# A change to a kernel

A Trainium2 kernel in raw Bass. Each change is traced through the code before it is run; then its result is given, and at the end why.

## The inputs

From the reference program:

~~~python
kernel_name = 'mk_sandwich_d1_jaxref_r8_d59c61'
~~~

The reference program's inputs, by name, type and shape:

~~~text
L0_attn_inputs: float32 [2, 1024, 128]
L0_attn_ln1_g: float32 [128]
L0_attn_ln1_b: float32 [128]
L0_attn_Wq: float32 [128, 16, 8]
L0_attn_Wk: float32 [128, 16, 8]
L0_attn_Wv: float32 [128, 16, 8]
L0_attn_Whq: float32 [16, 8, 32]
L0_attn_Whk: float32 [16, 8, 32]
L0_attn_Wo: float32 [16, 8, 128]
L0_attn_ln2_g: float32 [128]
L0_attn_ln2_b: float32 [128]
L0_attn_W1: float32 [128, 512]
L0_attn_b1: float32 [512]
L0_attn_W2: float32 [512, 128]
L0_attn_b2: float32 [128]
L0_ffn_ln1_w: float32 [4, 128]
L0_ffn_ln2_w: float32 [4, 128]
L0_ffn_wq: float32 [4, 128, 1024]
L0_ffn_wk: float32 [4, 128, 256]
L0_ffn_wv: float32 [4, 128, 256]
L0_ffn_wo: float32 [4, 1024, 128]
L0_ffn_wr: float32 [4, 128, 8]
L0_ffn_wg: float32 [4, 8, 128, 256]
L0_ffn_wu: float32 [4, 8, 128, 256]
L0_ffn_wd: float32 [4, 8, 256, 128]
~~~

## The kernel

This version passes the check below. Parts that the changes do not touch are left out, as marked.

~~~python
from contextlib import ExitStack
import numpy as np
import concourse.bass as bass
from concourse import mybir
F32 = mybir.dt.float32
F32R = mybir.dt.float32r
BF16 = mybir.dt.bfloat16
ALU = mybir.AluOpType
ACT = mybir.ActivationFunctionType
AX = mybir.AxisListType
P = 128
B, SEQ, D = 2, 1024, 128
TPB = SEQ // P
NT = B * TPB
H1, F1, NB, MLP = 16, 8, 32, 512
HG = 4
NG1 = H1 // HG
MCH = MLP // P
CLUSTER = 0.1
L, NH, NKV, HD, FF, E = 4, 16, 4, 64, 256, 8
GQ = NH // NKV
WE = 2 * FF + 2 * D
TRI = [t * (t + 1) // 2 for t in range(TPB + 1)]
NEG = -1.0e9
CH = 512
NCH = SEQ // CH
TPC = TPB // NCH
HEADS = NKV * B
WG = GQ * HD + 2 * HD
def max_pieces(t):
    keys = (t + 1) * P
    return [(h, k0, min(k0 + CH, keys)) for h in range(GQ) for k0 in range(0, keys, CH)]
PIECES = [sum(len(max_pieces(i)) for i in range(t)) for t in range(TPB + 1)]
N_MAX2 = PIECES[TPB]
N_MAXED = N_MAX2 + 1
def chunk_maxima(n, c):
    return [("M", n, t, m) for t in range(c * TPC, (c + 1) * TPC) for m in range(len(max_pieces(t)))]
def projections(n, c):
    return [("P", n, c, u) for u in range(3)]
EARLY = projections(0, 0) + [("W", j) for j in range(TPB // 2)] + projections(0, 1) + chunk_maxima(0, 0) + [("J", 0, 0)]
MAIN = chunk_maxima(0, 1) + [("J", 0, 1)] + projections(1, 0) + [("W", j) for j in range(TPB // 2, TPB)] + projections(1, 1)
for head in range(1, HEADS):
    for half in range(NCH):
        MAIN += chunk_maxima(head, half) + [("J", head, half)] + (projections(head + 1, half) if head + 1 < HEADS else [])
N_PAIR = MAIN.index(("J", 0, 1)) + 1
BANK = {item: 6 + i % 2 for i, item in enumerate(EARLY)}
# ... lines 47 to 51 left out
UNITS = B * E * 4
EXPERTS = L * B * E
NORMS = 4 * L
def unit(n):
    return n // UNITS, n // (UNITS // B) % B, n // 4 % E, n // 2 % 2, n % 2
STEPS = [(t, kt) for t in range(TPB) for kt in range(t + 1)]
# ... lines 58 to 60 left out
    for key, (_, after) in plan.items():
# ... lines 62 to 64 left out
    def seen(a, engine):
        if a[0] == engine or "land" in (a[0], engine):
            return end[a]
        return end[a] + handover + late * (a[0] == "tensor")
    def arrive(key):
        ready[key] = max([0] + [seen(a, key[0]) for a in plan[key][1]])
    def start(key):
        if key[0] == "land":
            return ready[key]
        before = order["tensor"][-1][0] if order["tensor"] else "S"
        turn = key[0] == "tensor" and (key[1][0] in narrow) != (before in narrow)
        return max(ready[key], free.get(key[0], 0) + switch * turn)
# ... lines 77 to 92 left out
    def stage(engine, name, cost, *after):
        plan[engine, name] = (cost, [a for a in after if a])
# ... lines 95 to 124 left out
CLUSTER_PREPARE = cluster_order(False, True)
CLUSTER_BOTH = cluster_order(True, True)
CLUSTER_ATTEND = cluster_order(True, False)
def network_order():
    plan, last = {}, {}
    def stage(engine, name, cost, *after):
        kind = engine, name[0]
        plan[engine, name] = (cost, [a for a in after if a] + ([last[kind]] if kind in last and engine != "land" else []))
        last[kind] = engine, name
    def ring(l, item):
        free = BEFORE[item]
        if free:
            return [reader(l, free)]
        q = 4 * l
        if BANK[item] >= 4:
            q, h = q + (BANK[item] < 6), BANK[item] % 2
            return [("scalar", ("Nh", q, h)), ("vector", ("Nl", q, h))]
        return [("vector", ("Hf", UNITS * l - 1))] if l else []
    def reader(l, item):
        return ("scalar" if item[0] in "JW" else "vector", (item[0], l, *item[1:]))
    def norm(q, b, ready, old, banks):
        for h in range(2):
            stage("scalar", ("Ns", q, h), 560, ready, ("tensor", ("T", q - 1, 1)) if q else None)
        stage("vector", ("Nv", q), 1560, ("scalar", ("Ns", q, 1)))
        stage("scalar", ("Nd", q), 1500, ("vector", ("Nv", q)))
        stage("vector", ("Nm", q), 1700, ("scalar", ("Nd", q)))
        for h in range(2):
            stage("tensor", ("T", q, h), 500, ("vector", ("Nm", q)), *banks[h])
            stage("scalar", ("Nh", q, h), 650, ("tensor", ("T", q, h)), *old)
            stage("vector", ("Nl", q, h), 700, ("scalar", ("Nh", q, h)))
    def experts_done(l, b):
        g = B * l + b
        for c in range(2):
            stage("scalar", ("Yc", g, c), 630, ("tensor", ("Y", (g * E + E - 1) * 4 + 2 * c + 1)), ("tensor", ("T", 4 * l + 2 + b, 1)))
            stage("tensor", ("Yt", g, c), 500, ("scalar", ("Yc", g, c)))
            stage("vector", ("Yx", g, c), 700, ("tensor", ("Yt", g, c)))
        stage("vector", ("Nc", 4 * (l + 1) + b), 650, ("vector", ("Yx", g, 1)))
    def weights(l):
        stage("sync", ("Aw", l), 4500, ("vector", ("Nc", 4 * l - 1)) if l else None)
        stage("land", ("Aw", l), 2500, ("sync", ("Aw", l)))
        stage("scalar", ("Wa", l), 2200, ("land", ("Aw", l)), ("tensor", ("G", B * l - 1)) if l else None)
        stage("vector", ("Wb", l), 2600, ("scalar", ("Wa", l)))
    def ring_item(l, item):
# ... lines 168 to 185 left out
            if u < 2:
                stage("gpsimd", ("L", l, n, c, u), 1320, ("scalar", ("H", l, n, c, u)), experts)
                return
            stage("vector", ("K", l, n, c), 900, ("scalar", ("H", l, n, c, u)))
            routed = [("vector", ("Gb", B * l - 1)), ("land", ("Gd", B * l - 1))] if l and n == 0 and c == 0 else []
            stage("sync", ("R", l, n, c), 2500, ("vector", ("P", l, n, c, u)), older and ("gpsimd", ("A", *older, 2)), *routed)
            stage("land", ("R", l, n, c), 3400, ("sync", ("R", l, n, c)))
            stage("sync", ("Q", l, n, c, 0), 2700, ("scalar", ("H", l, n, c, 1)), experts)
            stage("sync", ("Q", l, n, c, 1), 1000, ("gpsimd", ("L", l, n, c, 1)), ("sync", ("Q", l, n, c, 0)))
            stage("land", ("Q", l, n, c), 4000, ("sync", ("Q", l, n, c, 1)))
        elif what == "M":
            t, m = part
            _, k0, k1 = max_pieces(t)[m]
            stage("tensor", ("M", l, n, t, m), max(200, (k1 - k0) / 2.3) + 100 * (k1 == (t + 1) * P), ("land", ("Q", l, n, t // TPC)),
                  ("vector", ("K", l, n, t // TPC)), *turn)
            stage("vector", ("M", l, n, t, m), 150 + 1.04 * (k1 - k0), ("tensor", ("M", l, n, t, m)),
                  ("tensor", ("J", l, n - 1, t // TPC)) if n else None)
        else:
            c = part[0]
            if c:
                stage("vector", ("X", l, n), 180, last["vector", "M"])
            stage("tensor", ("J", l, n, c), 200, ("vector", ("X", l, n)) if c else last["vector", "M"], *turn)
            stage("scalar", ("J", l, n, c), 280, ("tensor", ("J", l, n, c)), ("land", ("J", l, n - 1, c)) if n else None)
            stage("sync", ("J", l, n, c), 560, ("scalar", ("J", l, n, c)))
            stage("land", ("J", l, n, c), 1800, ("sync", ("J", l, n, c)))
    def attended_step(l, g):
        def step(g):
            return (l, g // TRI[TPB], *STEPS[g % TRI[TPB]])
        _, n, t, kt = step(g)
        T = n * TPB + t
        def back(engine, what, k):
            return (engine, (what, *step(g - k))) if g >= k else None
        def tile(engine, what, k):
            return (engine, (what, l, *divmod(T - k, TPB))) if T >= k else None
# ... lines 220 to 236 left out
    def route(l, b):
        g, q = B * l + b, 4 * l + 2 + b
        stage("tensor", ("G", g), 3400, ("vector", ("Nl", q, 1)), *z_free(l, 5 * b + 2))
        stage("vector", ("Ga", g), 800, ("tensor", ("G", g)), ("gpsimd", ("A", l, HEADS - 1, NCH - 1, 2)))
        stage("scalar", ("Ge", g), 1500, ("vector", ("Ga", g)))
        stage("vector", ("Gb", g), 3600, ("scalar", ("Ge", g)), ("tensor", ("Gt", g - 1, 1)) if g else None)
        for h in range(2):
            stage("tensor", ("Gt", g, h), 500, ("vector", ("Gb", g)), *z_free(l, 5 * b + 3 + h))
            stage("scalar", ("Gc", g, h), 630, ("tensor", ("Gt", g, h)), ("land", ("Gd", g - 1)) if g else None)
        stage("sync", ("Gd", g), 600, ("scalar", ("Gc", g, 1)))
        stage("land", ("Gd", g), 3000, ("sync", ("Gd", g)))
    def z_free(l, z):
        if z < 2:
            return [("scalar", ("J", l, HEADS - 1, 1))]
        b, z = divmod(z - 2, 5)
        g, q = B * l + b, 4 * l + 2 + b
        return ([("scalar", ("Nh", q, z)), ("vector", ("Nl", q, z))] if z < 2 else [("vector", ("Ga", g))] if z == 2
                else [("scalar", ("Gc", g, z - 3))])
    def expert_weights(w):
        l = w // (B * E)
        stage("sync", ("Ew", w), 2000, ("gpsimd", ("El", w - 2)) if w > 1 else None,
              ("tensor", ("S", l, HEADS - 1, TPB - 1, TPB - 1)) if w % (B * E) == 1 else None)
        stage("land", ("Ew", w), 2500, ("sync", ("Ew", w)))
        stage("scalar", ("Eh", w), 950, ("land", ("Ew", w)), ("tensor", ("Y", 4 * w - 5)) if w > 1 else None,
              ("tensor", ("S", l, HEADS - 1, TPB - 1, TPB - 1)) if w % (B * E) == 1 else None)
        stage("gpsimd", ("El", w), 1950, ("scalar", ("Eh", w)))
# ... lines 263 to 276 left out
        bank = [("vector", ("O", l, HEADS - 1, TPB - 1))] if b == 0 else [("scalar", ("Gc", g, 1))]
# ... lines 278 to 309 left out
NETWORK = network_order()
def ds(i, n=1):
    return bass.ds(i, n)
class Norm:
    def __init__(self, sem, name, kind, eps, src, out, turned=None):
        self.square = None
        self.kind, self.eps, self.src, self.out, self.turned = kind, eps, src, out, turned
        self.vec, self.act, self.ten = sem(name + "_vec"), sem(name + "_act"), sem(name + "_ten")
        self.centred = 6 if kind == "ln" else 0
        self.var_ready = self.centred + 5
        self.out_ready = self.centred + 10
        self.steps_vec = self.out_ready + (4 if turned else 0)
        self.steps_act = 5
        self.steps_ten = 4 if turned else 0
    def full(self, c):
        return self.out_ready + c + 1
def program(nc, x_in, ln1_g, ln1_b, Wq, Wk, Wv, Whq, Whk, Wo, ln2_g, ln2_b, W1, b1, W2, b2,
            f_ln1, f_ln2, wq, wk, wv, wo, wr, wg, wu, wd, cos_in, sin_in, out):
    with ExitStack() as ctx:
        def sem(name):
            return ctx.enter_context(nc.semaphore(name))
        def sb(name, shape, dt=F32, where=ctx):
            return where.enter_context(nc.sbuf_tensor(name, shape, dt))
        psA = ctx.enter_context(nc.psum_tensor("psA", [P, 6, 512], F32))
        psS, psM = psA[:, 0:4, :], psA[:, 4:6, :]
        psO = [ctx.enter_context(nc.psum_tensor(f"psO{i}", [P, 512], F32)) for i in range(2)]
        psS1, psM1 = psA[:, 0:3, :], psA[:, 3:6, :]
        banks = [psA[:, i, :] for i in range(6)] + [psO[0][:, :], psO[1][:, :]]
# ... lines 338 to 347 left out
        identb = sb("identb", [P, P], BF16)
# ... lines 349 to 407 left out
        maskq = sb("maskq", [P, P], BF16, where=second)
        maskk = sb("maskk", [P, P], BF16, where=second)
        ones64 = sb("ones64", [P, HD], where=second)
        def over(name, shape, dt, *others):
            below, above = ExitStack(), ExitStack()
            tile = sb(name, shape, dt, where=below)
            below.close()
            others = [sb(n, s, d, where=above) for n, s, d in others]
            above.close()
            sb(name + "_held", shape, dt, where=second)
            return [tile] + others
# ... lines 419 to 421 left out
        ks = [sb(f"ks_{b}", [P, 2, SEQ], F32R, where=second) for b in range(B)]
        vv = [outer[:, :, :].rearrange("p t d -> p (t d)").rearrange("p (t n) -> p t n", t=TPB),
              sb("vv_1", [P, TPB, NKV * HD], where=second)]
        mxp = sb("mxp", [P, 2, GQ * TPC], where=second)
        mxq = sb("mxq", [P, NCH, GQ * TPC], where=second)
        mrow2 = [sb(f"mrow2_{c}", [GQ * TPC, P], F32R, where=second) for c in range(NCH)]
# ... lines 428 to 442 left out
        qs1 = [qs1_0, qs1_1]
# ... lines 444 to 450 left out
        routing = nc.dram_tensor("routing_weights", (L * B, E, SEQ), F32, kind="Internal").ap()
        kept = nc.dram_tensor("outer_kept", (P, NT * D), F32, kind="Internal").ap()
# ... lines 453 to 465 left out
        s_qk1, s_ex1, s_pv1 = sem("scores1"), sem("exp1"), sem("pv1")
        s_oc1, s_ot1, s_on1 = sem("out1_copied"), sem("out1_turned"), sem("out1_normed")
        s_a1t, s_a1s, s_wo1, s_wo1x = sem("attn1_turned"), sem("attn1_stored"), sem("wo1_in_psum"), sem("wo1_added")
        s_up1, s_re1, s_dn1, s_dx1 = sem("up1_in_psum"), sem("relu1"), sem("down1_in_psum"), sem("down1_added")
        s_r1, s_r2 = sem("outer1_updated"), sem("outer2_updated")
        s_cs2, s_cs1, s_c2l = sem("constants2_made"), sem("constants1_zeroed"), sem("constants2_loaded")
        s_aw = sem("attention_weights_loaded")
        s_wsh, s_wsl = sem("attention_weights_high"), sem("attention_weights_low")
        s_ksp, s_tb, s_tbs = sem("outer_kept"), sem("tables_turned"), sem("tables_stored")
        s_vp, s_vs = sem("values_in_psum"), sem("values_stored")
        s_pj, s_rp, s_rot = sem("qk2_in_psum"), sem("rope_products"), sem("rope_halves_swapped")
        s_ad, s_hi, s_lo, s_kl, s_dup = sem("roped"), sem("stack2_high"), sem("q_stack2_low"), sem("k_stack2_low"), sem("stacks2_stored")
        s_ms, s_mr, s_jt, s_mc, s_rw = (sem("max2_scores"), sem("max2_taken"), sem("max2_turned"), sem("max2_copied"),
                                        sem("max2_in_stack"))
        s_qk, s_ex, s_su, s_pv = sem("scores2"), sem("exp2"), sem("probabilities_summed"), sem("pv2")
        s_dn, s_rd, s_at, s_wo, s_wx = (sem("denominator_in_psum"), sem("denominator_inverted"),
                                        sem("attention_normed"), sem("wo2_in_psum"), sem("wo2_added"))
        s_nc, s_ns, s_nr, s_nv, s_nd, s_ni, s_nm = (sem("half_clipped"), sem("half_squared"), sem("half_square_sums"), sem("half_variance"),
                                                    sem("half_deviation"), sem("half_deviation_inverted"), sem("half_scaled"))
        s_nt, s_nh, s_nl = sem("half_turned"), sem("x_high"), sem("x_low")
        s_rl, s_rv, s_re = sem("router_logits_in_psum"), sem("router_steps"), sem("router_exp")
        s_ct, s_cth, s_gd = sem("routing_weights_turned"), sem("routing_weights_copied"), sem("routing_weights_in_dram")
        s_qz = sem("q_stack2_zeroed")
        s_ew = [sem(f"expert_weights_loaded_{i}") for i in range(2)]
        s_wb = [sem(f"routing_weights_spread_{i}") for i in range(3)]
        s_eh, s_el = sem("expert_weights_high"), sem("expert_weights_low")
# ... lines 492 to 494 left out
        N_ROUTE = 19
        PV_FREE = 2 * TPB + 2
        N_CS2 = 8 + E + 5
        N_ATTN = HEADS * TRI[TPB]
        def half(t, b):
            return t[:, b * TPB:(b + 1) * TPB, :]
        def clips(q):
            return max(q - 1, 0)
        def norm_vector(v, n, run=0, gain=None, bias=None, start=()):
# ... lines 504 to 507 left out
            def done(ins):
                nonlocal k
                k += 1
                ins.then_inc(n.vec, 1)
            def own():
                v.wait_ge(n.vec, base + k)
# ... lines 514 to 532 left out
            for c in range(4):
                ts = slice(4 * c, 4 * c + 4)
                done(nc.vector.tensor_tensor(n.out[:, ts, :], x[:, ts, :], rstd[:, ts].unsqueeze(2).broadcast_to([P, 4, D]), ALU.mult))
            def whole(c, dst):
                v.wait_ge(n.ten, tbase + c + 1)
                if bias is None:
                    done(nc.vector.tensor_scalar(dst, psM[:, c % 2, :], gain, None, ALU.mult))
                else:
                    done(nc.vector.tensor_scalar(dst, psM[:, c % 2, :], gain, bias, ALU.mult, ALU.add))
# ... lines 542 to 544 left out
        def norm_scalar(a, n, run=0, start=()):
            base, vbase = run * n.steps_act, run * n.steps_vec
            x = n.src
            for s, value in start:
                a.wait_ge(s, value)
            for c in range(4):
                if n.kind == "ln":
                    a.wait_ge(n.vec, vbase + n.centred - 3 + c)
                    x = normed
                nc.scalar.activation(n.square[:, 4 * c:4 * c + 4, :], x[:, 4 * c:4 * c + 4, :], ACT.Square).then_inc(n.act, 1)
            a.wait_ge(n.vec, vbase + n.var_ready)
            nc.scalar.activation(std[:, :], veps[:, :], ACT.Sqrt).then_inc(n.act, 1)
        def norm_tensor(t, n, run=0):
            vbase = run * n.steps_vec
            for c in range(4):
                t.wait_ge(n.vec, vbase + n.out_ready - 3 + c)
                if c >= 2:
                    t.wait_ge(n.vec, vbase + n.full(c - 2))
                for i in range(4):
                    ins = nc.tensor.transpose(psM[:, c % 2, i * P:(i + 1) * P], normed[:, 4 * c + i, :], ident[:, :])
                ins.then_inc(n.ten, 1)
        def z_bank(z):
            return 4 + z % 2
        def expert_bank(b, c):
            return (6 if b == 0 else 4) + c
        def turned_bank(q, h):
            return banks[z_bank(5 * (q % 2) + h) if q // 2 % 2 else expert_bank(q % 2, h)]
        block = ctx.enter_context(nc.Block())
        @block.sync
        def _(sp):
# ... lines 575 to 587 left out
            for m in range(MCH):
                sp.dma_start(b1c[:, m:m + 1], b1[m * P:(m + 1) * P].rearrange("(p a) -> p a", a=1)).then_inc(s_w1, 16)
            sp.dma_start(b2r[:, :], b2.rearrange("(a d) -> a d", a=1).broadcast_to([P, D])).then_inc(s_w1, 16)
            with sp.Fori(0, NG1) as g:
                for b in range(B):
# ... lines 593 to 605 left out
            for what, *i in NETWORK["sync"]:
                if what == "Aw":
                    l = i[0]
                    if l:
                        sp.wait_ge(s_nc, clips(4 * l - 1))
                    sp.dma_start(wst[:, :, 0:GQ * HD], wq[l].rearrange("d (g n) -> d g n", g=NKV)).then_inc(s_aw, 16)
                    for j in range(2):
                        k0 = (GQ + j) * HD
                        sp.dma_start(wst[:, :, k0:k0 + HD], wk[l].rearrange("d (g n) -> d g n", g=NKV)).then_inc(s_aw, 16)
                    sp.dma_start(wvst[:, :], wv[l]).then_inc(s_aw, 16)
                    for q in range(2):
# ... lines 617 to 634 left out
                elif what == "B":
# ... lines 636 to 638 left out
                    if k > 2:
                        sp.wait_ge(s_hw, 2 * (k - 2))
                    sp.dma_start(spread[:, k % 3, :], routing[B * l + b, e:e + 1, c * CH:(c + 1) * CH].broadcast_to([P, CH])).then_inc(s_wb[k % 3], 16)
                else:
                    l, n, c, *part = i
# ... lines 644 to 656 left out
                        for e in range(2):
                            for r in range(2):
                                sp.dma_start(qs1[b][r * HD:(r + 1) * HD, c, e:GQ:2, :].bitcast(F32),
                                             qt[e * HD:(e + 1) * HD, :, :].bitcast(F32)).then_inc(s_dup, 16)
                    elif what == "Q":
                        sp.wait_ge(s_lo, 2 * u + 2)
                        sp.dma_start(qs2[b][HD:P, c, 0:GQ:2, :].bitcast(F32), qs2[b][0:HD, c, 1:GQ:2, :].bitcast(F32)).then_inc(s_dup, 16)
                    elif what == "J":
                        sp.wait_ge(s_mc, u + 1)
                        if l and n == 1:
                            sp.wait_ge(s_qz, NCH * (l - 1) + c + 1)
                        sp.dma_start(qs2[b][0:1, c, :, :].bitcast(F32).rearrange("a h (t n) -> a (h t) n", t=TPC),
                                     mrow2[c][:, :].bitcast(F32)).then_inc(s_rw, 16)
            sp.wait_ge(s_nc, clips(NORMS - 1))
            sp.dma_start(outer[:, :, :].rearrange("p t d -> p (t d)"), kept).then_inc(s_x, 16)
            sp.wait_ge(s_r2, 1)
            sp.dma_start(out.rearrange("b (t p) d -> p (b t) d", p=P), outer[:, :, :]).then_inc(s_out, 16)
            sp.wait_ge(s_out, 16)
        N_GAIN = 16 * (4 + 3)
        N_W1 = 16 * (2 * L + 2 + MCH + 2 * H1)
        N_AW = 16 * 9
        @block.gpsimd
        def _(g_):
            g = nc.gpsimd
            g_.sem_inc(s_su, 4)
# ... lines 682 to 694 left out
            for u in range(2 * NT):
                dst = (qb, kb)[u // NT][:, u % NT, :].rearrange("p (h n) -> p h n", h=H1)
                g_.wait_ge(s_smb, 2 * u + 2)
                g.tensor_tensor(dst, dst, smr[:, u % 2, :].unsqueeze(2).broadcast_to([P, H1, NB]), ALU.mult).then_inc(s_smn, 1)
            g_.wait_ge(s_v32c, 2)
            g_.wait_ge(s_qkv_sb, NT)
# ... lines 701 to 707 left out
            g_.wait_ge(s_r1, 1)
            g.memset(maskq[:, :], 0.0).then_inc(s_cs2, 1)
            g.memset(maskk[:, :], 0.0).then_inc(s_cs2, 1)
            g.memset(ones64[:, :], 1.0).then_inc(s_cs2, 1)
            g.memset(identb[:, :], 0.0).then_inc(s_cs2, 1)
            for b in range(B):
                g.memset(qs2[b][0:HD, :, :, :].bitcast(F32), 0.0).then_inc(s_cs2, 1)
                g.memset(ks[b][0:HD, 1, :].bitcast(F32), 0.0).then_inc(s_cs2, 1)
            for e in range(E):
                g.memset(order[:, e:e + 1], float(E - e)).then_inc(s_cs2, 1)
# ... lines 718 to 724 left out
            for b in range(B):
                g.memset(ks[b][0:1, 1, :].bitcast(F32), 1.0).then_inc(s_cs2, 1)
            for what, *i in NETWORK["gpsimd"]:
                if what == "S":
# ... lines 729 to 747 left out
                elif what == "L":
# ... lines 749 to 751 left out
                    if l and n == 1:
                        g_.wait_ge(s_yd, UNITS * l)
                        if w == 0:
                            g.memset(qs2[1][0:HD, c, 0:GQ:2, :].bitcast(F32), 0.0).then_inc(s_qz, 1)
                    g.tensor_tensor(qs2[n % B][:, c, 2 * w + 1, :], ra[:, w, :], qt[:, w, :], ALU.subtract).then_inc(s_lo, 1)
                elif what == "El":
# ... lines 758 to 765 left out
        def _(a):
# ... lines 767 to 836 left out
            for what, *i in NETWORK["scalar"]:
# ... lines 838 to 859 left out
                elif what == "Nh":
# ... lines 861 to 863 left out
                    if w:
                        a.wait_ge(s_pj, 3 * ((l * HEADS + HEADS - B + b) * NCH + 1) + 3)
                        a.wait_ge(s_vp, NT // 2 * l + 4 * b + 4)
                    elif l:
# ... lines 868 to 870 left out
                elif what == "W":
# ... lines 872 to 874 left out
                    if l:
                        a.wait_ge(s_pv, l * N_ATTN + 4)
                    act(vv[j // 4][:, 2 * (j % 4):2 * (j % 4) + 2, :].rearrange("p t n -> p (t n)"), banks[BANK["W", j]], ACT.Copy).then_inc(s_vs, 1)
                elif what == "S":
                    l, n, t, kt = i
                    k = TRI[t] + kt
                    n_ex = (l * HEADS + n) * TRI[TPB] + k
                    a.wait_ge(s_qk, n_ex + 1)
                    a.wait_ge(s_pv, n_ex + 1)
                    a.wait_ge(s_su, n_ex + 1)
                    act(prob[:, k % 4, :], psS[:, k % 2, :], ACT.Exp, scale=float(HD) ** -0.5).then_inc(s_ex, 1)
                elif what == "J":
                    l, n, c = i
                    u = (l * HEADS + n) * NCH + c
                    a.wait_ge(s_jt, u + 1)
                    if u > 1:
                        a.wait_ge(s_rw, 16 * (u - 1))
                    act(mrow2[c][:, :], banks[BANK["J", n, c]][0:GQ * TPC, 0:P], ACT.Copy, scale=-1.0).then_inc(s_mc, 1)
                elif what == "H":
                    l, n, c, w = i
                    it, b = l * HEADS + n, n % B
                    u, cs = it * NCH + c, slice(c * CH, (c + 1) * CH)
                    if n >= B:
                        a.wait_ge(s_qk, (it - B) * TRI[TPB] + (TRI[TPC] if w < 2 and c == 0 else TRI[TPB]))
                    a.wait_ge(s_ad, 3 * u + w + 1)
                    if w < 2:
                        if u:
                            a.wait_ge(s_dup, 80 * u)
                        act(qt[:, w, :], ra[:, w, :], ACT.Copy).then_inc(s_hi, 1)
                    else:
                        act(ks[b][0:HD, 0, cs], ra[0:HD, 2, :], ACT.Copy).then_inc(s_hi, 1)
                        act(ks[b][HD:P, 1, cs], ra[HD:P, 2, :], ACT.Copy).then_inc(s_hi, 1)
                elif what == "Ge":
                    g = i[0]
                    a.wait_ge(s_rv, N_ROUTE * g + 3)
                    act(rt[:, 0, :, :], rt[:, 0, :, :], ACT.Exp).then_inc(s_re, 1)
                elif what == "Gc":
                    g, h = i
                    a.wait_ge(s_ct, 2 * g + h + 1)
                    if g:
                        a.wait_ge(s_gd, 16 * g)
                    act(wrow[:, h * CH:(h + 1) * CH], banks[z_bank(5 * (g % B) + 3 + h)][0:E, :], ACT.Copy).then_inc(s_cth, 1)
                elif what == "Eh":
                    w = i[0]
# ... lines 919 to 924 left out
                elif what == "Si":
                    n = i[0]
                    a.wait_ge(s_gu, n + 1)
                    if n > 2:
                        a.wait_ge(s_hl, n - 2)
                    act(gate[:, n % 3, :], banks[2 * n % 4], ACT.Silu).then_inc(s_si, 1)
                elif what == "Hh":
                    n = i[0]
# ... lines 933 to 936 left out
                elif what == "Yc":
                    g, c = i
                    a.wait_ge(s_yd, (g * E + E - 1) * 4 + 2 * c + 2)
                    a.wait_ge(s_nt, 2 * (4 * (g // B) + 2 + g % B) + 2)
                    act(nbc[:, c * CH:(c + 1) * CH], banks[expert_bank(g % B, c)], ACT.Copy).then_inc(s_yc, 1)
            norm_scalar(a, n7, 0)
        @block.tensor
        def _(t_):
# ... lines 945 to 952 left out
            for T in range(NT):
# ... lines 954 to 956 left out
                mm(psS[:, T % 4, 0:3 * P], xT[:, T * P:(T + 1) * P], w_qkv[:, :, :].rearrange("p a n -> p (a n)"),
                   start=True, stop=True).then_inc(s_qkv, 1)
            for n in range(8):
                side, c = n // 4, n % 4
# ... lines 961 to 967 left out
            for u in range(2 * NT):
                side, T = u // NT, u % NT
                t_.wait_ge(s_turn_sb, side * 4 + T // 4 + 1)
                if u >= 2:
                    t_.wait_ge(s_sma, 2 * (u - 2) + 2)
                mm(psO[u % 2][:, :], (turned, xT)[side][:, T * P:(T + 1) * P], bd[:, side, :], start=True, stop=True).then_inc(s_lg, 1)
            def heads(order, g, b, g_next, b_next):
                it, it_next = g * B + b, g_next * B + b_next
# ... lines 976 to 1046 left out
            for c in range(4):
                t_.wait_ge(s_a1s, c + 1)
                for i in range(4):
                    T = 4 * c + i
# ... lines 1051 to 1053 left out
            def up1(c):
                t_.wait_ge(n2.vec, n2.full(c))
                for m in range(MCH):
                    n = c * MCH + m
                    if n >= 4:
                        t_.wait_ge(s_re1, n - 3)
                    mm(psS[:, n % 4, :], w_up[:, m * P:(m + 1) * P], xT[:, c * 512:(c + 1) * 512],
                       start=True, stop=True).then_inc(s_up1, 1)
# ... lines 1062 to 1082 left out
            def z_vacant(l, z):
                if z < 2:
                    t_.wait_ge(s_mc, (l + 1) * HEADS * NCH)
                    return
                b, z = divmod(z - 2, 5)
# ... lines 1088 to 1095 left out
            def vacant(l, item):
                before = BEFORE[item]
                if before is None:
                    if BANK[item] >= 4:
                        q = 4 * l + (BANK[item] < 6)
                        t_.wait_ge(s_nh, 2 * q + BANK[item] % 2 + 1)
                        t_.wait_ge(s_nl, 2 * q + BANK[item] % 2 + 1)
                    elif l:
                        t_.wait_ge(s_si, UNITS * l)
                        t_.wait_ge(s_hf, UNITS * l)
                    return
                what, n, *part = before
                it = l * HEADS + n
                if what == "W":
                    t_.wait_ge(s_vs, NT // 2 * l + n + 1)
                elif what == "P":
                    t_.wait_ge(s_rp, 2 * (3 * (it * NCH + part[0]) + part[1] + 1))
                elif what == "M":
                    t_.wait_ge(s_mr, it * N_MAXED + PIECES[part[0]] + part[1] + 1)
                else:
                    t_.wait_ge(s_mc, it * NCH + part[0] + 1)
            def project(l, n, c, w):
                g, b = n // B, n % B
                xs = slice(b * SEQ + c * CH, b * SEQ + (c + 1) * CH)
                ws = slice(w * P, (w + 1) * P)
                t_.wait_ge(s_wsl, 3 * l + 3)
                t_.wait_ge(s_nl, 2 * (4 * l + b) + c + 1)
                vacant(l, ("P", n, c, w))
                dst = banks[BANK["P", n, c, w]]
                mm(dst, wah[:, g, ws], xh[:, xs], start=True, stop=False)
                mm(dst, wal[:, g, ws], xh[:, xs], start=False, stop=False)
                mm(dst, wah[:, g, ws], xl[:, xs], start=False, stop=True).then_inc(s_pj, 1)
            def project_values(l, j):
                t_.wait_ge(s_wsl, 3 * l + 3)
                t_.wait_ge(s_nl, 2 * (4 * l + j // 4) + 2)
                vacant(l, ("W", j))
                for k in range(2):
                    ts = slice((2 * j + k) * P, (2 * j + k + 1) * P)
                    dst = banks[BANK["W", j]][:, k * NKV * HD:(k + 1) * NKV * HD]
                    mm(dst, xh[:, ts], wvh[:, :], start=True, stop=False)
                    mm(dst, xh[:, ts], wvl[:, :], start=False, stop=False)
                    ins = mm(dst, xl[:, ts], wvh[:, :], start=False, stop=True)
                ins.then_inc(s_vp, 1)
            def maximum(l, n, t, m):
                it, c, b = l * HEADS + n, t // TPC, n % B
                if m == 0 and t % TPC == 0:
                    u = it * NCH + c
                    t_.wait_ge(s_dup, 80 * (u + 1))
                    t_.wait_ge(s_hi, 4 * u + 4)
                    t_.wait_ge(s_kl, u + 1)
                vacant(l, ("M", n, t, m))
                bank = banks[BANK["M", n, t, m]]
                h, k0, k1 = max_pieces(t)[m]
                diagonal = k1 == (t + 1) * P
                ins = mm(bank[:, 0:k1 - k0], qs1[b][:, c, h, t % TPC * P:(t % TPC + 1) * P], ks[b][:, 0, k0:k1],
                         start=True, stop=not diagonal)
                if diagonal:
                    ins = mm(bank[:, k1 - k0 - P:k1 - k0], identb[:, :], maskq[:, :], start=False, stop=True)
                ins.then_inc(s_ms, 1)
            def turn_maximum(l, n, c):
                t_.wait_ge(s_mr, (l * HEADS + n) * N_MAXED + (PIECES[TPC], N_MAXED)[c])
                vacant(l, ("J", n, c))
                nc.tensor.transpose(banks[BANK["J", n, c]][0:GQ * TPC, 0:P], mxq[:, c, :], ident[:, :]).then_inc(s_jt, 1)
            def scores2(l, n, t, kt):
                it, b = l * HEADS + n, n % B
                i = TRI[t] + kt
                c, qs = t // TPC, slice(t % TPC * P, (t % TPC + 1) * P)
                if kt == 0:
                    t_.wait_ge(s_rw, 16 * (it * NCH + c + 1))
                if l and n == 0 and t == 0:
                    t_.wait_ge(s_si, UNITS * l)
                    t_.wait_ge(s_hf, UNITS * l)
                t_.wait_ge(s_ex, it * TRI[TPB] + i + 3)
                tile = slice(kt * P, (kt + 1) * P)
                mm(psS[:, i % 2, :], ks[b][:, 0, tile], qs1[b][:, c, :, qs], start=True, stop=False)
                ins = mm(psS[:, i % 2, :], ks[b][:, 1, tile], qs2[b][:, c, :, qs], start=False, stop=(kt < t))
                if kt == t:
                    ins = mm(psS[:, i % 2, :], identb[:, :], maskk[:, :].unsqueeze(1).broadcast_to([P, GQ, P]), start=False, stop=True)
                ins.then_inc(s_qk, 1)
            def values(l, n, t, kt):
                it, g, b = l * HEADS + n, n // B, n % B
                i = TRI[t] + kt
                if n < B and t == 0:
                    t_.wait_ge(s_vs, NT // 2 * l + 4 * b + 4)
                t_.wait_ge(s_ex, it * TRI[TPB] + i + 5)
                if kt == 0:
                    t_.wait_ge(s_wx, it * TPB + t + 1)
                for q in range(2):
                    ins = mm(psO[t % 2][q * HD:(q + 1) * HD, 0:256], vv[b][:, kt, g * HD:(g + 1) * HD], prob[:, i % 4, q * 256:(q + 1) * 256],
                             start=(kt == 0), stop=(kt == t))
                ins.then_inc(s_pv, 1)
            def denominator(l, n, t):
                it = l * HEADS + n
                total = prob[:, 0, :] if t == 0 else psum_k[:, t % 2, :]
                if t != 0:
                    t_.wait_ge(s_su, it * TRI[TPB] + TRI[t] + t + 5)
                else:
                    t_.wait_ge(s_ex, it * TRI[TPB] + 5)
                    t_.wait_ge(s_wx, it * TPB + 1)
                for q in range(2):
                    ins = mm(psO[t % 2][q * HD:(q + 1) * HD, 256:512], ones64[:, :], total[:, q * 256:(q + 1) * 256],
                             start=True, stop=True)
                ins.then_inc(s_dn, 1)
            def out_projection(l, n, t):
                t_.wait_ge(s_at, (l * HEADS + n) * TPB + t + 2)
                for i in range(2):
                    ins = mm(psO[t % 2][:, 0:D], att[:, t % 2, i * P:(i + 1) * P],
                             wos[:, n // B, i, :], start=(i == 0), stop=(i == 1))
                ins.then_inc(s_wo, 1)
            def expand(dst, w, w0, cs):
                mm(dst, eh[w % 2][:, w0:w0 + P], xh[:, cs], start=True, stop=False)
                mm(dst, eh[w % 2][:, w0:w0 + P], xl[:, cs], start=False, stop=False)
                return mm(dst, el[w % 2][:, w0:w0 + P], xh[:, cs], start=False, stop=True)
            def up2(n):
# ... lines 1210 to 1213 left out
                if n % UNITS < 2:
                    t_.wait_ge(s_ex, (l + 1) * N_ATTN + 4)
                    t_.wait_ge(s_mc, (l + 1) * HEADS * NCH)
                else:
                    t_.wait_ge(s_si, n - 1)
                    t_.wait_ge(s_hf, n - 1)
                expand(banks[2 * n % 4], n // 4, f * P, cs)
                expand(banks[(2 * n + 1) % 4], n // 4, FF + f * P, cs).then_inc(s_gu, 1)
            def down2(n):
                l, b, e, c, f = unit(n)
# ... lines 1224 to 1232 left out
                mm(dst, el[w % 2][:, w0:w0 + D], hidh[:, n % 3, :], start=False, stop=False)
                mm(dst, eh[w % 2][:, w0:w0 + D], hidl[:, n % 3, :], start=False, stop=final).then_inc(s_yd, 1)
            t_.wait_ge(s_tbs, 2)
            for what, *i in NETWORK["tensor"]:
# ... lines 1237 to 1295 left out
        def _(v):
# ... lines 1297 to 1309 left out
            def off(u):
                dst = (qb, kb)[u // NT][:, u % NT, :].rearrange("p (h n) -> p h n", h=H1)
                lg = psO[u % 2][:, :].rearrange("p (h n) -> p h n", h=H1)
                v.wait_ge(s_lg, u + 1)
                vec.tensor_reduce(smm[:, u % 2, :], lg, AX.X, ALU.max).then_inc(s_sma, 1)
                v.wait_ge(s_sma, 2 * u + 1)
                vec.tensor_tensor(dst, lg, smm[:, u % 2, :].unsqueeze(2).broadcast_to([P, H1, NB]), ALU.subtract).then_inc(s_sma, 1)
# ... lines 1317 to 1328 left out
            def heads(order, g, b, g_next, b_next):
                it, it_next = g * B + b, g_next * B + b_next
                for what, *i in order["vector"]:
# ... lines 1332 to 1351 left out
                    elif what == "M":
# ... lines 1353 to 1355 left out
                        v.wait_ge(s_mm1, it_next * N_MAX1 + m + 1)
                        vec.tensor_reduce(mxp1[:, m // 2, m % 2:m % 2 + 1], psM1[:, (m + 1) % 3, :], AX.X, ALU.max).then_inc(s_mr1, 1)
                    elif what == "J":
                        v.wait_ge(s_mr1, it_next * (N_MAX1 + 1) + N_MAX1 + 1)
                        vec.tensor_tensor(mxq1[:, :], mxp1[:, :, 0], mxp1[:, :, 1], ALU.max).then_inc(s_mr1, 1)
                    elif what == "C":
                        c = i[0]
                        v.wait_ge(s_pv1, it * 2 * TPB + (c + 1) * TPB + PV_FREE)
                        vec.tensor_copy(osb[:, c, :], psO[c][:, :]).then_inc(s_oc1, 1)
                    elif what == "D":
# ... lines 1366 to 1372 left out
                        vec.tensor_tensor(attn1[:, b * TPB + 4 * c:b * TPB + 4 * c + 4, ds(g * (HG * F1), HG * F1)]
                                          .rearrange("p t (h f) -> p t h f", h=HG), tok[:, :, :, 0:F1],
                                          rd1[:, :, :].unsqueeze(3).broadcast_to([P, 4, HG, F1]), ALU.mult).then_inc(s_on1, 1)
            heads(CLUSTER_PREPARE, 0, 0, 0, 0)
            with v.Fori(0, NG1 - 1) as g:
# ... lines 1378 to 1393 left out
            v.wait_ge(s_dx1, 4)
            vec.tensor_tensor(inner[:, :, :], inner[:, :, :], b2r[:, :].unsqueeze(1).broadcast_to([P, NT, D]), ALU.add).then_inc(s_dx1, 1)
            norm_vector(v, n3, start=((s_dx1, 5),))
            v.wait_ge(n3.vec, n3.steps_vec)
# ... lines 1398 to 1402 left out
            def normalise(it, t):
                v.wait_ge(s_dn, it * TPB + t + 3)
                if t == 0:
                    v.wait_ge(s_pv, it * TRI[TPB] + 5)
                v.wait_ge(s_at, it * TPB + t + 1)
                vec.reciprocal(rden[:, :], psO[t % 2][:, 256:512]).then_inc(s_rd, 1)
                v.wait_ge(s_rd, it * TPB + t + 1)
                vec.tensor_tensor(att[:, t % 2, :], psO[t % 2][:, 0:256], rden[:, :], ALU.mult).then_inc(s_at, 1)
            def rope(l, n, c, w):
                u, cs = (l * HEADS + n) * NCH + c, slice(c * CH, (c + 1) * CH)
                v.wait_ge(s_pj, 3 * u + w + 1)
                if u:
                    if w < 2:
                        v.wait_ge(s_lo, 2 * (u - 1) + w + 1)
                    else:
                        v.wait_ge(s_kl, u)
                bank = banks[BANK["P", n, c, w]]
                vec.tensor_tensor(rb[:, w, :], bank, sinT[:, cs], ALU.mult).then_inc(s_rp, 1)
                vec.tensor_tensor(ra[:, w, :], bank, cosT[:, cs], ALU.mult).then_inc(s_rp, 1)
            def maximum(l, n, t, m):
                it, c, (h, k0, k1) = l * HEADS + n, t // TPC, max_pieces(t)[m]
                if m == 0 and t % TPC == 0:
                    if it:
                        v.wait_ge(s_jt, (it - 1) * NCH + c + 1)
                    if c:
                        v.wait_ge(s_mr, it * N_MAXED + PIECES[TPC])
                v.wait_ge(s_ms, it * N_MAX2 + PIECES[t] + m + 1)
                col = h * TPC + t % TPC
                dst = mxp[:, k0 // CH, col:col + 1] if c else mxq[:, 0, col:col + 1]
                vec.tensor_reduce(dst, banks[BANK["M", n, t, m]][:, 0:k1 - k0], AX.X, ALU.max).then_inc(s_mr, 1)
            def route(g, steps):
                lg = rt[:, 4, :, :]
                first_of = order[:, :].unsqueeze(1).broadcast_to([P, TPB, E])
                def each(x):
                    return r1[:, x, :].unsqueeze(2).broadcast_to([P, TPB, E])
                for k in steps:
                    if k:
                        v.wait_ge(s_rv, N_ROUTE * g + k)
                    if k == 0:
                        z = banks[z_bank(5 * (g % B) + 2)]
                        ins = vec.tensor_reduce(lg, z[:, 0:TPB * 2 * E].rearrange("p (t a e) -> p t e a", t=TPB, a=2), AX.X, ALU.add)
                    elif k == 1:
                        ins = vec.tensor_reduce(r1[:, 0, :], lg, AX.X, ALU.max)
                    elif k == 2:
                        ins = vec.tensor_tensor(rt[:, 0, :, :], lg, each(0), ALU.subtract)
                    elif k == 3:
                        ins = vec.tensor_reduce(r1[:, 0, :], rt[:, 0, :, :], AX.X, ALU.max)
                    elif k == 4:
                        ins = vec.tensor_tensor(rt[:, 1, :, :], rt[:, 0, :, :], each(0), ALU.is_equal)
                    elif k == 5:
                        ins = vec.tensor_tensor(rt[:, 2, :, :], rt[:, 1, :, :], first_of, ALU.mult)
                    elif k == 6:
                        ins = vec.tensor_reduce(r1[:, 1, :], rt[:, 2, :, :], AX.X, ALU.max)
                    elif k == 7:
                        ins = vec.tensor_tensor(rt[:, 1, :, :], rt[:, 2, :, :], each(1), ALU.is_equal)
                    elif k == 8:
                        ins = vec.scalar_tensor_tensor(out=rt[:, 3, :, :], in0=rt[:, 1, :, :], scalar=-2.0, in1=rt[:, 0, :, :],
                                                       op0=ALU.mult, op1=ALU.add)
                    elif k == 9:
                        ins = vec.tensor_reduce(r1[:, 2, :], rt[:, 3, :, :], AX.X, ALU.max)
                    elif k == 10:
                        ins = vec.tensor_tensor(rt[:, 4, :, :], rt[:, 3, :, :], each(2), ALU.is_equal)
                    elif k == 11:
                        ins = vec.tensor_tensor(rt[:, 2, :, :], rt[:, 4, :, :], first_of, ALU.mult)
                    elif k == 12:
                        ins = vec.tensor_reduce(r1[:, 1, :], rt[:, 2, :, :], AX.X, ALU.max)
                    elif k == 13:
                        ins = vec.tensor_tensor(rt[:, 4, :, :], rt[:, 2, :, :], each(1), ALU.is_equal)
                    elif k == 14:
                        ins = vec.tensor_tensor(rt[:, 5, :, :], rt[:, 1, :, :], rt[:, 4, :, :], ALU.add)
                    elif k == 15:
                        ins = vec.tensor_tensor(rt[:, 5, :, :], rt[:, 5, :, :], rt[:, 0, :, :], ALU.mult)
                    elif k == 16:
                        ins = vec.tensor_tensor(r1[:, 3, :], r1[:, 0, :], r1[:, 2, :], ALU.add)
                    elif k == 17:
                        ins = vec.reciprocal(r1[:, 3, :], r1[:, 3, :])
                    else:
                        ins = vec.tensor_tensor(comb[:, :, :], rt[:, 5, :, :], each(3), ALU.mult)
                    ins.then_inc(s_rv, 1)
            for what, *i in NETWORK["vector"]:
# ... lines 1483 to 1488 left out
                elif what == "Nc":
# ... lines 1490 to 1493 left out
                    else:
                        v.wait_ge(s_yx, 2 * (B * (l - 1) + b) + 2)
                    vec.tensor_scalar(half(inner, b), half(inner, b), 100.0, -100.0, ALU.min, ALU.max).then_inc(s_nc, 1)
                elif what == "Nv":
                    q = i[0]
                    b = q % 2
                    for h in range(2):
                        v.wait_ge(s_ns, 2 * q + h + 1)
                        vec.tensor_reduce(vsum[:, b * TPB + 4 * h:b * TPB + 4 * h + 4], nb[:, 4 * h:4 * h + 4, :], AX.X, ALU.add).then_inc(s_nr, 1)
                    v.wait_ge(s_nr, 2 * q + 2)
                    hs = slice(b * TPB, b * TPB + TPB)
                    vec.tensor_scalar(veps[:, hs], vsum[:, hs], 1.0 / D, 1e-5, ALU.mult, ALU.add).then_inc(s_nv, 1)
                elif what == "Nm":
# ... lines 1507 to 1512 left out
                    for h in range(2):
                        ts = slice(4 * h, 4 * h + 4)
                        vec.tensor_tensor(nb[:, ts, :], half(inner, b)[:, ts, :],
                                          rstd[:, b * TPB + 4 * h:b * TPB + 4 * h + 4].unsqueeze(2).broadcast_to([P, 4, D]), ALU.mult).then_inc(s_nm, 1)
                elif what == "Nl":
                    q, h = i
# ... lines 1519 to 1574 left out
_INS = ["L0_attn_inputs", "L0_attn_ln1_g", "L0_attn_ln1_b", "L0_attn_Wq", "L0_attn_Wk", "L0_attn_Wv", "L0_attn_Whq",
# ... lines 1576 to 1578 left out
def rope_tables():
    inv = (1.0 / np.float32(10000.0) ** (np.arange(0, HD, 2, dtype=np.float32) / np.float32(HD))).astype(np.float32)
    f = np.arange(SEQ, dtype=np.float32)[:, None] * inv
    c, s = np.cos(f).astype(np.float32), np.sin(f).astype(np.float32)
    return np.concatenate([c, c], 1), np.concatenate([-s, s], 1)
def kernel(**inputs):
# ... lines 1585 to 1589 left out
    for name, a in [(n, inputs[n]) for n in _INS] + [("rope_cos", cos), ("rope_sin", sin)]:
        a = np.ascontiguousarray(a)
        arrays[f"in_{name}"] = a
        args.append(nc.dram_tensor(f"in_{name}", a.shape, mybir.dt.from_np(a.dtype), kind="ExternalInput").ap())
    args.append(nc.dram_tensor("out_0", (B, SEQ, D), F32, kind="ExternalOutput").ap())
# ... lines 1595 to 1598 left out
~~~

## The check

Each version is built for the chip and then run in the instruction-level simulator with its race detector on. The run must end, and the outputs must be finite and agree with the reference within bounds. A version can fail by a data race, a semaphore race, a deadlock, NaN or inf, wrong values, a read of memory that it has not written, or a refusal by the build. The simulator fills memory that was never written with NaN and refuses most reads of bytes that still belong to an earlier tile.

## Change 1, to the kernel above

~~~diff
--- before.py
+++ after.py
@@ -29,7 +29,8 @@
 WG = GQ * HD + 2 * HD
 def max_pieces(t):
     keys = (t + 1) * P
-    return [(h, k0, min(k0 + CH, keys)) for h in range(GQ) for k0 in range(0, keys, CH)]
+    return [(h, w, k0, min(k0 + CH, keys)) for k0 in range(0, keys, CH) for w in (max(1, CH // (keys - k0)),)
+            for h in range(0, GQ, w)]
 PIECES = [sum(len(max_pieces(i)) for i in range(t)) for t in range(TPB + 1)]
 N_MAX2 = PIECES[TPB]
 N_MAXED = N_MAX2 + 1
@@ -195,10 +196,10 @@
             stage("land", ("Q", l, n, c), 4000, ("sync", ("Q", l, n, c, 1)))
         elif what == "M":
             t, m = part
-            _, k0, k1 = max_pieces(t)[m]
-            stage("tensor", ("M", l, n, t, m), max(200, (k1 - k0) / 2.3) + 100 * (k1 == (t + 1) * P), ("land", ("Q", l, n, t // TPC)),
+            _, w, k0, k1 = max_pieces(t)[m]
+            stage("tensor", ("M", l, n, t, m), w * max(115, (k1 - k0) / 2.2) + (90 + w * 35) * (k1 == (t + 1) * P), ("land", ("Q", l, n, t // TPC)),
                   ("vector", ("K", l, n, t // TPC)), *turn)
-            stage("vector", ("M", l, n, t, m), 150 + 1.04 * (k1 - k0), ("tensor", ("M", l, n, t, m)),
+            stage("vector", ("M", l, n, t, m), 150 + 1.04 * w * (k1 - k0), ("tensor", ("M", l, n, t, m)),
                   ("tensor", ("J", l, n - 1, t // TPC)) if n else None)
         else:
             c = part[0]
@@ -475,8 +476,8 @@
         s_vp, s_vs = sem("values_in_psum"), sem("values_stored")
         s_pj, s_rp, s_rot = sem("qk2_in_psum"), sem("rope_products"), sem("rope_halves_swapped")
         s_ad, s_hi, s_lo, s_kl, s_dup = sem("roped"), sem("stack2_high"), sem("q_stack2_low"), sem("k_stack2_low"), sem("stacks2_stored")
-        s_ms, s_mr, s_jt, s_mc, s_rw = (sem("max2_scores"), sem("max2_taken"), sem("max2_turned"), sem("max2_copied"),
-                                        sem("max2_in_stack"))
+        s_ms, s_mr, s_jt, s_mc = (sem("max2_scores"), sem("max2_taken"), sem("max2_turned"), sem("max2_copied"))
+        s_rw = [sem(f"max2_in_stack_{c}") for c in range(NCH)]
         s_qk, s_ex, s_su, s_pv = sem("scores2"), sem("exp2"), sem("probabilities_summed"), sem("pv2")
         s_dn, s_rd, s_at, s_wo, s_wx = (sem("denominator_in_psum"), sem("denominator_inverted"),
                                         sem("attention_normed"), sem("wo2_in_psum"), sem("wo2_added"))
@@ -666,7 +667,7 @@
                         if l and n == 1:
                             sp.wait_ge(s_qz, NCH * (l - 1) + c + 1)
                         sp.dma_start(qs2[b][0:1, c, :, :].bitcast(F32).rearrange("a h (t n) -> a (h t) n", t=TPC),
-                                     mrow2[c][:, :].bitcast(F32)).then_inc(s_rw, 16)
+                                     mrow2[c][:, :].bitcast(F32)).then_inc(s_rw[c], 16)
             sp.wait_ge(s_nc, clips(NORMS - 1))
             sp.dma_start(outer[:, :, :].rearrange("p t d -> p (t d)"), kept).then_inc(s_x, 16)
             sp.wait_ge(s_r2, 1)
@@ -888,7 +889,7 @@
                     u = (l * HEADS + n) * NCH + c
                     a.wait_ge(s_jt, u + 1)
                     if u > 1:
-                        a.wait_ge(s_rw, 16 * (u - 1))
+                        a.wait_ge(s_rw[c], 16 * (l * HEADS + n))
                     act(mrow2[c][:, :], banks[BANK["J", n, c]][0:GQ * TPC, 0:P], ACT.Copy, scale=-1.0).then_inc(s_mc, 1)
                 elif what == "H":
                     l, n, c, w = i
@@ -1145,12 +1146,15 @@
                     t_.wait_ge(s_kl, u + 1)
                 vacant(l, ("M", n, t, m))
                 bank = banks[BANK["M", n, t, m]]
-                h, k0, k1 = max_pieces(t)[m]
+                h, w, k0, k1 = max_pieces(t)[m]
+                bank = bank[:, 0:w * (k1 - k0)].rearrange("p (h n) -> p h n", h=w)
                 diagonal = k1 == (t + 1) * P
-                ins = mm(bank[:, 0:k1 - k0], qs1[b][:, c, h, t % TPC * P:(t % TPC + 1) * P], ks[b][:, 0, k0:k1],
-                         start=True, stop=not diagonal)
+                for i in range(w):
+                    ins = mm(bank[:, i, :], qs1[b][:, c, h + i, t % TPC * P:(t % TPC + 1) * P], ks[b][:, 0, k0:k1],
+                             start=(i == 0), stop=not diagonal)
                 if diagonal:
-                    ins = mm(bank[:, k1 - k0 - P:k1 - k0], identb[:, :], maskq[:, :], start=False, stop=True)
+                    ins = mm(bank[:, :, k1 - k0 - P:k1 - k0], identb[:, :], maskq[:, :].unsqueeze(1).broadcast_to([P, w, P]),
+                             start=False, stop=True)
                 ins.then_inc(s_ms, 1)
             def turn_maximum(l, n, c):
                 t_.wait_ge(s_mr, (l * HEADS + n) * N_MAXED + (PIECES[TPC], N_MAXED)[c])
@@ -1161,7 +1165,7 @@
                 i = TRI[t] + kt
                 c, qs = t // TPC, slice(t % TPC * P, (t % TPC + 1) * P)
                 if kt == 0:
-                    t_.wait_ge(s_rw, 16 * (it * NCH + c + 1))
+                    t_.wait_ge(s_rw[c], 16 * (it + 1))
                 if l and n == 0 and t == 0:
                     t_.wait_ge(s_si, UNITS * l)
                     t_.wait_ge(s_hf, UNITS * l)
@@ -1420,16 +1424,16 @@
                 vec.tensor_tensor(rb[:, w, :], bank, sinT[:, cs], ALU.mult).then_inc(s_rp, 1)
                 vec.tensor_tensor(ra[:, w, :], bank, cosT[:, cs], ALU.mult).then_inc(s_rp, 1)
             def maximum(l, n, t, m):
-                it, c, (h, k0, k1) = l * HEADS + n, t // TPC, max_pieces(t)[m]
+                it, c, (h, w, k0, k1) = l * HEADS + n, t // TPC, max_pieces(t)[m]
                 if m == 0 and t % TPC == 0:
                     if it:
                         v.wait_ge(s_jt, (it - 1) * NCH + c + 1)
                     if c:
                         v.wait_ge(s_mr, it * N_MAXED + PIECES[TPC])
                 v.wait_ge(s_ms, it * N_MAX2 + PIECES[t] + m + 1)
-                col = h * TPC + t % TPC
-                dst = mxp[:, k0 // CH, col:col + 1] if c else mxq[:, 0, col:col + 1]
-                vec.tensor_reduce(dst, banks[BANK["M", n, t, m]][:, 0:k1 - k0], AX.X, ALU.max).then_inc(s_mr, 1)
+                dst = (mxp[:, k0 // CH, :] if c else mxq[:, 0, :]).rearrange("p (h t) -> p h t", t=TPC)[:, h:h + w, t % TPC]
+                bank = banks[BANK["M", n, t, m]][:, 0:w * (k1 - k0)].rearrange("p (h n) -> p h n", h=w)
+                vec.tensor_reduce(dst, bank, AX.X, ALU.max).then_inc(s_mr, 1)
             def route(g, steps):
                 lg = rt[:, 4, :, :]
                 first_of = order[:, :].unsqueeze(1).broadcast_to([P, TPB, E])
~~~

### Trace

1. The diff, hunk by hunk.
 - `max_pieces` now yields `(h, w, k0, k1)`, with `w` heads sharing one piece. PIECES, N_MAX2, N_MAXED, EARLY, MAIN, N_PAIR and BANK all derive from it.
 - The `ring_item` "M" branch unpacks the four fields and changes two costs in the plan.
 - `s_rw` becomes a list of NCH = 2 semaphores.
 - The sync "J" DMA increments `s_rw[c]`.
 - Scalar "J" waits on `s_rw[c]`, guarding `mrow2[c]`.
 - Tensor `maximum` issues `w` matmuls into one bank and one 3-D mask matmul.
 - `scores2` waits on `s_rw[c]`.
 - Vector `maximum` reduces `[P, w, n]` into a strided `[P, w]` of mxp or mxq.

2. Piece lists by hand (P = 128, CH = 512, GQ = 4).
 - t=0: keys 128, w = 4, one piece (0,4,0,128).
 - t=1: keys 256, w = 2, pieces h = 0, 2.
 - t=2: 512//384 = 1, four pieces. t=3: four pieces.
 - t=4: k0=0 gives 512//640 = 0, raised to 1, so four pieces; k0=512 leaves 128 keys, w = 4, one piece.
 - t=5: 4+2. t=6: 4+4. t=7: 4+4.
 - The counts 1,2,4,4,5,6,8,8 total 38, so PIECES[4] = 11, N_MAX2 = 38, N_MAXED = 39.
 - Each w divides GQ, and w·(k1−k0) is at most 512 fp32, which is one bank.

3. Do the mask and the grouping coincide? w > 1 needs at most 256 remaining keys, so k1 = keys and `diagonal` holds. A non-diagonal piece has w = 1, start=True and stop=True. No multi-head piece ends without its stopping mask matmul.

4. Do several heads in one bank damage each other's accumulation? Only i = 0 has `start=(i == 0)`. The Trainium skill's PSUM page says a starting matmul clears the written bits of the whole 2 KiB bank on the quadrants it writes, and that a later matmul without the flag overwrites where the bit is clear. Each output covers 128 partitions, so all four quadrants are cleared.
 - For t=0, head 0 starts columns 0:128; heads 1, 2, 3 find clear bits at 128:256, 256:384 and 384:512 and overwrite. The mask then adds on all 512 columns, whose bits are set.
 - For t=1, heads use 0:256 and 256:512; the mask view `bank[:, :, 128:256]` hits 128:256 and 384:512.
 - For t=4, the second piece is the t=0 shape over keys 512:640.

 Had `start` been true for every i, the data would have survived but earlier bits would be cleared and the mask would overwrite scores; the code avoids that.

5. Operand shapes. The mask output is `[P, w, P]`, and the moving operand `maskq[:, :].unsqueeze(1).broadcast_to([P, w, P])` has the same extents, at most 512 columns. The stationary operand is identb `[P, P]` bf16. The head matmuls are 128 or 256 columns for w > 1. `qs1[b][:, c, h + i, ...]` peaks at h+i = 3. The w = 1 case gives `[P, 1, n]` views, equivalent to the former ones. Moving and output sizes are within the bank limit.

6. Vector side. The source is `[P, w, n]`, reduced over X to `[P, w]`, the form already used in `tensor_reduce(r1[:, 0, :], lg, AX.X, ALU.max)`. The destination `(h t)` view indexed `[:, h:h + w, t % TPC]` addresses columns (h+i)·4 + t%4, the same as the former `col`. Does every column get written? For c = 0, t = 0..3 covers heads 0..3 in `mxq[:, 0, :]`: 16 columns. For c = 1, each of t = 4..7 has k0 = 0 and k0 = 512 for all heads, so both halves of mxp are full. Neither buffer keeps an unwritten entry; the "X" instruction itself is in lines left out.

7. Counts across engines. Tensor increments `s_ms` once per piece, through the last `ins`; in the diagonal case that is the mask matmul, queued after the heads, and the TensorE page says MATMULs complete in program order. Vector waits `it * N_MAX2 + PIECES[t] + m + 1`: first trip 1; it=1, t=4, m=4 gives 38+15+5... PIECES[4] is 11, not 15, so the number is 38+11+5 = 54, the 54th matmul group. `s_mr` for J(0,0) is 11; for J(0,1) it is 39, being 38 reductions plus X; J(1,0) waits 39+11 = 50. `vacant` uses `it * N_MAXED + PIECES[part[0]] + part[1] + 1` with the same tables.

8. Buffer reuse. M for c = 1 waits `s_mr >= it*39 + 11`, which includes the earlier head's X and so protects mxp. M for c = 0 waits `s_jt >= (it - 1)*2 + 1`, so the previous transpose has read `mxq[:, 0, :]`.

9. Does the altered bank rotation break a hand-over? EARLY now has 3+4+3+11+1 = 22 items on banks 6 and 7, and N_PAIR falls from 33 to 28. The MAIN assignment and BEFORE are in lines 47 to 51, left out. In the printed part, `vacant` waits by item rather than by fixed parity, and J's `s_mr` wait covers every maximum of its chunk, so the last J's `s_mc` releases the ring banks whatever the rotation. `z_vacant` and `up2` use that full `s_mc` count. Before values touch banks 6 and 7, `scores2` waits for J(0,0)'s DMA, which follows `s_mc`; that J itself followed the other EARLY bank's last reduction.

10. Could the new costs order the queues into a cycle? `stage` chains each kind per engine, and the "M" dependencies keep their names. `turn` and the planner are left out; nothing printed shows an order that contradicts a wait.

11. The split `s_rw`. J for iteration it and chunk c increments `s_rw[c]` by one DMA's 16. Scalar, before overwriting `mrow2[c]`, waits `16 * (l * HEADS + n)`: none needed at it=0 (the guard `u > 1` skips u = 0, 1), 16 at it=1, 496 at the last it=31. Since the sync DMA waits `s_mc >= u + 1`, at most one DMA per semaphore is in flight, and an exact 16-multiple cannot be filled by partial counts of another. `scores2` waits `16 * (it + 1)`: 16 first, 512 last.

 Was the old joint wait ordering anything else? For c = 1 it also implied J(it,0), which `scores2` at t=0 has already awaited. For c = 0 it implied J(it−1,1), awaited at t=4 of the previous iteration. All printed uses of `s_rw` are indexed. One extra semaphore is requested; the total is not fully visible, but the printed names stay under the 256 on the core, of which some are reserved.

12. Rewriting of qs2 row 0: H for n ≥ 2 waits on `s_qk` of iteration it−2, and those scores waited for their `s_rw[c]`, so the later low-part writes follow the landed maxima.

13. Weighing: the riskiest access is the shared-bank accumulation of several heads, closed by `start=(i == 0)` together with the bank-wide bit clear. No printed line yields a fault; what remains open is the unseen rotation and planner code. The forecast is a pass.

Verdict before the run: it passes the check (chance of passing: 88 in 100).

### Result

The version passed the check.

## Why change 1 passed

A near version failed with a semaphore race:

~~~text
SemaphoreRace: PE (I-21791) waits for semaphore $185 max2_in_stack >= 240, which can be met by SP (I-367) (incremented it to 240) and also by SP (I-369) (incremented it to 256): on hardware the wait may pass after either.
~~~

From that version to this one:

~~~diff
--- before.py
+++ after.py
@@ -477,6 +477,6 @@
         s_pj, s_rp, s_rot = sem("qk2_in_psum"), sem("rope_products"), sem("rope_halves_swapped")
         s_ad, s_hi, s_lo, s_kl, s_dup = sem("roped"), sem("stack2_high"), sem("q_stack2_low"), sem("k_stack2_low"), sem("stacks2_stored")
-        s_ms, s_mr, s_jt, s_mc, s_rw = (sem("max2_scores"), sem("max2_taken"), sem("max2_turned"), sem("max2_copied"),
-                                        sem("max2_in_stack"))
+        s_ms, s_mr, s_jt, s_mc = (sem("max2_scores"), sem("max2_taken"), sem("max2_turned"), sem("max2_copied"))
+        s_rw = [sem(f"max2_in_stack_{c}") for c in range(NCH)]
         s_qk, s_ex, s_su, s_pv = sem("scores2"), sem("exp2"), sem("probabilities_summed"), sem("pv2")
         s_dn, s_rd, s_at, s_wo, s_wx = (sem("denominator_in_psum"), sem("denominator_inverted"),
@@ -668,5 +668,5 @@
                             sp.wait_ge(s_qz, NCH * (l - 1) + c + 1)
                         sp.dma_start(qs2[b][0:1, c, :, :].bitcast(F32).rearrange("a h (t n) -> a (h t) n", t=TPC),
-                                     mrow2[c][:, :].bitcast(F32)).then_inc(s_rw, 16)
+                                     mrow2[c][:, :].bitcast(F32)).then_inc(s_rw[c], 16)
             sp.wait_ge(s_nc, clips(NORMS - 1))
             sp.dma_start(outer[:, :, :].rearrange("p t d -> p (t d)"), kept).then_inc(s_x, 16)
@@ -890,5 +890,5 @@
                     a.wait_ge(s_jt, u + 1)
                     if u > 1:
-                        a.wait_ge(s_rw, 16 * (u - 1))
+                        a.wait_ge(s_rw[c], 16 * (l * HEADS + n))
                     act(mrow2[c][:, :], banks[BANK["J", n, c]][0:GQ * TPC, 0:P], ACT.Copy, scale=-1.0).then_inc(s_mc, 1)
                 elif what == "H":
@@ -1166,5 +1166,5 @@
                 c, qs = t // TPC, slice(t % TPC * P, (t % TPC + 1) * P)
                 if kt == 0:
-                    t_.wait_ge(s_rw, 16 * (it * NCH + c + 1))
+                    t_.wait_ge(s_rw[c], 16 * (it + 1))
                 if l and n == 0 and t == 0:
                     t_.wait_ge(s_si, UNITS * l)
~~~

The easiest place to break was the wait in `scores2` for a chunk's maxima to land. The near version used one `s_rw` for both chunks. Its message has PE waiting for `max2_in_stack >= 240`: `16 * (it * NCH + c + 1)` gives 15 increments, so u = 14, it = 7, c = 0. SP I-367 raises it to 240 and I-369 to 256, by the count the copies of J(7,0) and J(7,1). The scalar wait `16 * (u - 1)` requires only copy u−2, so neighbouring copies could be in flight together.

The passing version gives each chunk its own semaphore. Before rewriting `mrow2[c]` for a later head, scalar waits `a.wait_ge(s_rw[c], 16 * (l * HEADS + n))`, and sync issues that copy only after `s_mc >= u + 1`. So `s_rw[c]` has one copy in flight, and `16 * (it + 1)` has one increment that meets it.

The rule comes from the message. The Trainium skill's DMA page agrees: copies in flight on one semaphore can fill each other's counts. The original kernel passed with the joint `s_rw`. Likely its planned queue order put the PE wait ahead of the next copy, and the shorter piece lists moved that; the planner lines are left out, so this is not run.

On a chip. No chip run of this version is shown, and a pass in the simulator leaves that open.

The trace in hindsight. The forecast was right. Step 11 decided it: it pairs scalar's `16 * (l * HEADS + n)` with the sync wait `s_mc >= u + 1` and finds "at most one DMA per semaphore is in flight". Its values hold: 16 at it=1, 496 at it=31, 512 last. These counts recount too: 11, 38, 39, 22, N_PAIR 33 to 28, and 54 as the group number.

Steps 9 and 10 rest on the left-out bank and planner lines, step 12 on part of the gpsimd "L" branch, and step 6 on the unseen "X". The pass settles the bank rotation and the queue order for this build in the simulator.

To carry over. When a change shortens or reorders work between DMA completions that share a semaphore, check at each wait whether a later copy can be issued before the awaited one has landed; with one semaphore per buffer, find the wait that holds the next copy back.
